# A change to a kernel

A Trainium2 kernel in raw Bass. Each change is traced through the code before it is run; then its result is given, and at the end why.

## The inputs

From the reference program:

~~~python
kernel_name = 'mk_xattn_ffn_d2_seqx_r8_f33ca8'
~~~

The reference program's inputs, by name, type and shape:

~~~text
x: float32 [4, 512, 128]
ctx_768: float32 [4, 77, 96]
mask_BxS_bf1: bool [4, 512]
mask_BxS2_bf1: bool [4, 77]
L0_xattn_Wq: float32 [128, 128]
L0_xattn_bq: float32 [128]
L0_xattn_Wk: float32 [96, 128]
L0_xattn_bk: float32 [128]
L0_xattn_Wv: float32 [96, 128]
L0_xattn_bv: float32 [128]
L0_xattn_Wo: float32 [128, 128]
L0_xattn_bo: float32 [128]
L0_ffn_Wr: float32 [128, 8]
L0_ffn_br: float32 [8]
L0_ffn_W1: float32 [8, 128, 512]
L0_ffn_b1: float32 [8, 512]
L0_ffn_W2: float32 [8, 512, 128]
L0_ffn_b2: float32 [8, 128]
L1_xattn_Wq: float32 [128, 128]
L1_xattn_Wk: float32 [96, 128]
L1_xattn_Wv: float32 [96, 128]
L1_xattn_W_film_in: float32 [128, 256]
L1_xattn_b_film_in: float32 [256]
L1_xattn_W_film_out: float32 [128, 256]
L1_xattn_b_film_out: float32 [256]
L1_xattn_g_norm_in: float32 [128]
L1_xattn_b_norm_in: float32 [128]
L1_xattn_g_norm_out: float32 [128]
L1_xattn_b_norm_out: float32 [128]
L1_xattn_g_ffn: float32 [128]
L1_xattn_b_ffn: float32 [128]
L1_xattn_W1: float32 [128, 512]
L1_xattn_b1: float32 [512]
L1_xattn_W2: float32 [512, 128]
L1_xattn_b2: float32 [128]
L1_xattn_log_dt: float32 [128]
L1_xattn_A_re: float32 [128, 64]
L1_xattn_A_im: float32 [128, 64]
L1_xattn_C_re: float32 [128, 64]
L1_xattn_C_im: float32 [128, 64]
L1_xattn_D_skip: float32 [128]
L1_xattn_mod_gate: float32 []
L1_ffn_rhs: float32 [128, 128]
~~~

## The kernel

This version passes the check below. Parts that the changes do not touch are left out, as marked.

~~~python
from contextlib import ExitStack
import numpy as np
import concourse.bass as bass
from concourse import mybir
ALU = mybir.AluOpType
ACT = mybir.ActivationFunctionType
AX = mybir.AxisListType.X
F32 = mybir.dt.float32
BF16 = mybir.dt.bfloat16
U8 = mybir.dt.uint8
P = 128
B, S, D = 4, 512, 128
T = S // P
NK, DK = 77, 96
H0, HD0 = 16, 8
HG = H0 // 2
GROWS = HG * HD0 + HG
VSTEP = GROWS + HD0
VWIDE = HG * VSTEP + GROWS // 4
HP = H0 // 2
H1, HD1 = 4, 32
PIECES = 6
QROWS = PIECES * HD0
MROWS = 2
SROWS = QROWS + MROWS
E8, HC = 8, 4
HID = HC * P
TOPR = 4
NS = 64
CA, CC = 16, 32
DH = 32
ND = D // DH
NB = 2
EPS = 1e-5
SCALE0 = float(HD0) ** -0.5
SCALE1 = 1.0 / float(np.sqrt(np.float32(HD1)))
PICKED = -(2.0 ** 127)
SENTINEL = 2.0 ** 127
MASKED = -1e30
ROUND = 12582912.0
TWO_PI, PI_ = 6.283185, 3.1415925
QMAX = 127.0
W_COLS = [("wq", 128), ("wo", 128), ("wr", 8), ("bq", 1), ("bk", 1), ("bv", 1), ("b1", E8 * HC)]
V_COLS = [("wq1", 128), ("w1f", HID), ("w2f", HID), ("b1f", HC), ("gf", 1), ("bf", 1)]
G_COLS = [("wfi", 256), ("wfo", 256), ("rhsT", 128), ("are", 128), ("aim", 128), ("cre", 128), ("cim", 128)]
C_COLS = [("ident", 128), ("spread", HG * HD0), ("sign", 1), ("cosoff", 1), ("sinoff", 1), ("p1sign", 1), ("cvec", CC), ("avec", CA)]
R_COLS = [("br", E8), ("b2f", D), ("go", D), ("bout", D), ("gate", 1)]
R2_COLS = [("bo", D), ("gi", D), ("bi", D), ("bfi", 2 * D), ("bfo", 2 * D), ("logdt", D), ("dskip", D)]
X_COLS = [("ctxT", B * NK), ("wk", 128), ("wv", 128), ("wk1", 128), ("wv1", 128)]
def offsets(cols):
    at, out = 0, {}
    for name, width in cols:
        out[name] = (at, at + width)
        at += width
    return out, at
def setup_steps():
    return [("setup_k", 0, 0), ("setup_v", 0, 0)]
def kernel_steps():
    out = [("setup_film", 0, b) for b in range(B)] + [("setup_rhs", 0, 0), ("kgen_base", 0, 0)]
    for dh in range(ND):
        out += [("kgen_tables", 0, dh), ("kgen_mm", 0, dh)]
    return out + [("kgen_dft", 0, 0), ("kgen_spec", 0, 0)]
def head_steps(b):
    out = [("ln_stats", b, "attn"), ("ln_apply", b, "attn"), ("norm_T", b, "attn"), ("q_proj", b, 0), ("q_split", b, 0),
           ("q_split", b, 1)]
    out += [("v_place", b, 0)]
    out += [("smax", b, t) for t in range(T)]
    out += [("smax_T", b, 0)]
    for h in range(H0 + 1):
        if h < H0:
            out.append(("score", b, h))
        if h >= 1:
            out.append(("pv", b, h - 1))
        if h == HG + 1:
            out.append(("attn_sum", b, 0))
    out += [("attn_sum", b, 1), ("attn_norm", b, 0), ("o_proj", b, 0), ("ln_stats", b, "moe"), ("ln_apply", b, "moe"),
            ("norm_T", b, "moe"), ("router", b, 0), ("route_exp", b, 0), ("route_w", b, 0), ("w_T", b, 0),
            ("b2_add", b, 0)]
    return out
def moe_steps(b):
    out = []
    for e in range(E8 + 1):
        for c in range(HC):
            if e < E8:
                out.append(("moe_up", b, (e, c)))
            if e >= 1:
                out.append(("moe_down", b, (e - 1, c)))
    return out
def text_steps(b):
    out = [("ln_stats", b, "text"), ("ln_apply", b, "text"), ("norm_T", b, "text"), ("text_q", b, 0)]
    for t in range(T + 1):
        for r in range(TOPR):
            if t < T:
                out.append(("topk", b, (t, r)))
            if t >= 1 and r == 1:
                out.append(("am_T", b, t - 1))
            if t >= 1 and r == 2:
                out.append(("film", b, t - 1))
        if t < T:
            out.append(("topw", b, t))
    return out
def tail_steps(b):
    out = [("dft", b, 0), ("spectrum", b, 0), ("idft", b, 0), ("s4_out", b, 0), ("ln_stats", b, "ffn"),
            ("ln_apply", b, "ffn"), ("norm_T", b, "ffn"), ("ffn_up", b, 0), ("ffn_down", b, 0),
            ("ln_stats", b, "out"), ("ln_apply", b, "out"), ("ln_stats", b, "quant"), ("ln_apply", b, "quant"),
            ("quant", b, 0), ("quant_T", b, 0), ("quant_mm", b, 0)]
    return out
ORDER = """
# ... lines 109 to 115 left out
"""
def needed(step, former):
    kind, b, i = step
    if kind == "smax":
        return [("q_split", b, 1)]
    if kind == "v_place":
        return [("pv", b - 1, H0 - 1)] if b >= 1 else [("setup_v", 0, 0)]
    if kind == "attn_sum":
        return [("pv", b, HG * (i + 1) - 1)]
    if kind == "smax_T":
        return [("smax", b, T - 1)]
    if kind == "score":
        return [("smax_T", b, 0)] + ([("pv", b, i - NPT)] if i >= NPT else [])
    if kind == "pv":
        return [("score", b, i), ("v_place", b, 0)]
    if kind == "norm_T" and i == "moe" and b >= 2:
        return [former, ("moe_down", b - 2, (E8 - 1, T - 1))]
    if kind == "moe_up":
        e, c = i
        out = [("norm_T", b, "moe")]
        if e == 0 and c == 0 and b == 0:
            out.append(("b2_add", b, 0))
        return out
    if kind == "moe_down":
        e, t = i
        return [("moe_up", b, (e, HC - 1)), ("b2_add", b, 0)]
    if kind == "ln_stats" and i == "text":
        return [("moe_down", b, (E8 - 1, T - 1))]
    if kind == "topk":
        t, r = i
        return [("text_q", b, 0)] if r == 0 else [former]
    if kind == "am_T":
        return [("topw", b, i)]
    if kind == "film":
        return [("am_T", b, i)] + ([("kgen_spec", 0, 0)] if b == 0 else [])
    if kind == "topw":
        return [("topk", b, (i, TOPR - 1))]
    if kind == "dft":
        return [("film", b, T - 1)] + ([former] if former is not None else [])
    if kind == "ln_apply" and i == "text" and b == 0:
        return [former, ("kgen_spec", 0, 0)]
    if kind == "kgen_base":
        return [former, ("smax_T", 0, 0)]
    if kind == "setup_film" and i == 0:
        return [("setup_v", 0, 0), ("q_split", 0, 1)]
    return [former] if former is not None else []
def plan():
    streams = {
        "H": iter(setup_steps() + [s for b in range(B) for s in head_steps(b)]),
        "O": iter([s for b in range(B) for s in tail_steps(b)]),
        "T": iter([s for b in range(B) for s in text_steps(b)]),
        "K": iter(kernel_steps()),
        "E": iter([s for b in range(B) for s in moe_steps(b)]),
    }
    out, done, former = [], set(), dict.fromkeys(streams)
    for run in ORDER.split():
        name = run[0]
        for _ in range(int(run[1:] or 1)):
            step = next(streams[name])
            assert all(x in done for x in needed(step, former[name])), step
            former[name] = step
            done.add(step)
            out.append(step)
    assert all(next(s, None) is None for s in streams.values())
    return out
FILLS = {"setup_k": 2, "setup_v": 4, "setup_film": 1, "setup_rhs": 2, "norm_T": 1, "q_proj": 1, "smax": 3, "smax_T": 1,
         "score": 1, "attn_norm": 1, "o_proj": 1, "router": 1, "w_T": 1, "b2_add": 1, "text_q": 1, "topk": 1, "am_T": 1, "film": 1,
         "dft": 2, "idft": 1, "ffn_up": HC, "ffn_down": 1, "quant_T": 1, "quant_mm": 1, "kgen_mm": 1, "kgen_dft": 2}
SIDE = 4
NPT = 2
def place_fills(order):
    count, held, at, where = [0] * SIDE, set(), 0, {}
    def take(key):
        nonlocal at
        while at % SIDE in held:
            at += 1
        bank = at % SIDE
        where[key] = (bank, count[bank])
        count[bank] += 1
        at += 1
        return bank
    for kind, b, i in order:
        if kind == "topk":
            if i[1] == 0:
                take((kind, b, i[0], 0))
            continue
        for n in range(FILLS.get(kind, 0)):
            take((kind, b, i, n))
        if kind == "pv" and i % HG == 0:
            held.add(take(("pv", b, 0, i // HG)))
        if kind == "attn_sum":
            held.discard(where[("pv", b, 0, i)][0])
    return where
G_DVE = (["ra0", "ra1", "ra2", "rf", "rf2", "rs", "ar", "ai", "u", "uk", "r", "u32a", "u32k", "u32", "a32", "om", "om2",
# ... lines 210 to 213 left out
G_POOL = (["f1", "f2", "f3", "f4", "b1", "b2", "b3", "b4", "b5", "b6", "m1", "m2"]
          + [(n, i) for i in range(ND) for n in ("m1", "m2", "t1", "t2", "t3", "t4", "tab")] + ["skip"])
GD = {name: n + 1 for n, name in enumerate(G_DVE)}
GP = {name: n + 1 for n, name in enumerate(G_POOL)}
def GA(i, n):
    return 4 + 5 * i + n
LN_KINDS = ["attn", "moe", "text", "ffn", "out", "quant"]
def recurrent_layers(nc, x, w1, w2, wpack, vpack, cpack, rpack, gpack, r2pack, xpack, dftf, dfti, b2, tmask, vmask, out):
    order = plan()
    FILL = place_fills(order)
# ... lines 224 to 230 left out
    with ExitStack() as ctx:
        def sb(name, shape, dt=F32):
            return ctx.enter_context(nc.sbuf_tensor(name, shape, dt))
        def sem(name):
            return ctx.enter_context(nc.semaphore(name))
        AREA = 11680
        area = sb("area", [P, AREA])
        taken = {"first": 0, "later": 0}
        def view(use, shape, dt=F32):
# ... lines 240 to 242 left out
            taken[use] += words
            assert taken[use] <= AREA, (use, taken)
            v = area[0:shape[0], a:a + words]
            if dt != F32:
# ... lines 247 to 252 left out
        W = sb("W", [P, WN])
        V = sb("V", [P, VN])
        C = sb("C", [P, CN])
        R = sb("R", [P, RN])
        W1 = sb("W1", [P, E8, HID])
        W2 = sb("W2", [P, E8, HC, D])
        FW = sb("FW", [P, 2, 4 * P])
        FI = sb("FI", [P, 4, 2 * P])
# ... lines 261 to 263 left out
        G = view("first", [P, GN])
        R2 = view("first", [P, R2N])
        def wc(name):
            return W[:, wcol[name][0]:wcol[name][1]]
        def vc(name):
            return V[:, vcol[name][0]:vcol[name][1]]
        def cc(name):
            return C[:, ccol[name][0]:ccol[name][1]]
        def rc(name):
            return R[:, rcol[name][0]:rcol[name][1]]
        def gc(name):
            return G[:, gcol[name][0]:gcol[name][1]]
        def r2c(name):
            return R2[:, r2col[name][0]:r2col[name][1]]
        def xc(name):
            return XC[:, xcol[name][0]:xcol[name][1]]
        X = sb("X", [P, B, T, D])
        st = {k: sb("st_" + k, [P, T, 6]) for k in LN_KINDS}
        mv = {k: sb("mv_" + k, [P, T, 2]) for k in LN_KINDS}
        ve = {k: sb("ve_" + k, [P, T]) for k in LN_KINDS}
        rstd = {k: sb("rstd_" + k, [P, T]) for k in LN_KINDS}
        xn_head, xn_tail = sb("xn_head", [P, T, D]), sb("xn_tail", [P, T, D])
        xnorm = {"attn": xn_head, "moe": xn_head, "ffn": xn_tail,
                 "out": sb("xn_out", [P, T, D]), "quant": xn_tail}
        xn_text = view("later", [P, 2, T, D])
        xnT = {"attn": sb("xT_head", [P, S]), "text": view("later", [P, S]), "ffn": sb("xT_tail", [P, S])}
        xnT_moe = sb("xnT_moe", [P, 2, S])
        minus_half = sb("minus_half", [P, T])
        KM = sb("KM", [P, 2, HP, B * NK], BF16)
        KA = sb("KA", [P, HP, B * NK], BF16)
        VS = sb("VS", [NK, B, D])
        VP = sb("VP", [NK, 2, VWIDE])
        bo2 = sb("bo2", [P, D])
        bqs = sb("bqs", [P, 1])
        qs = sb("qs", [P, S])
        qr = sb("qr", [P, S])
        Q3 = sb("Q3", [P, 3, S], BF16)
        QA = sb("QA", [P, HP, S], BF16)
        mx = sb("mx", [P, T, H0])
        m2 = sb("M2", [P, MROWS, S], BF16)
        M2 = m2[0:H0]
        ZR = [m2.rearrange("p a s -> p (a s)").bitcast(F32), xnT["attn"]]
        PT = sb("PT", [NK, NPT, S])
        OV = qs
        OT = qr
        R14 = sb("R14", [P, T, 14])
        RM = sb("RM", [P, T, 8])
        RR = sb("RR", [P, T, 14])
        RD = sb("RD", [P, T, E8])
        RE = sb("RE", [P, T, E8])
        RS = sb("RS", [P, T, E8])
        RZ = sb("RZ", [P, T])
        RZi = sb("RZi", [P, T])
        RW = sb("RW", [P, 2, T, E8])
        RWT = xnT["attn"][0:E8, :]
        HT = sb("HT", [P, 2, HC, S])
        KB = sb("KB", [P, B, H1, NK])
        VT = sb("VT", [P, B * NK])
        FF = sb("FF", [NK + 1, B, 4 * D])
        ones1 = sb("ones1", [1, P], BF16)
        VMb = sb("VMb", [1, B * NK], BF16)
        TM = sb("TM", [P, B * T])
        rvar = sb("rvar", [P, 5, T])
        xn4 = view("later", [P, T, D])
        QT = view("later", [P, S])
        TOP = sb("TOP", [P, 2, H1, TOPR, 8])
        TW = view("later", [P, H1, NK])
        TE = view("later", [P, 2, H1, NK])
        TZ = sb("TZ", [P, 2, 3, H1])
        AM = sb("AM", [P, 2, NK + 1])
        AMT = sb("AMT", [NK + 1, 2, P])
        FAB = view("later", [P, 2, 2 * D])
        FCD = view("later", [P, 2, T, 2 * D])
        XM = view("later", [P, T, D])
        XR = view("later", [P, 2, NB, D])
        XI = view("later", [P, 2, NB, D])
        YR = view("later", [P, 2, NB, D])
        YI = view("later", [P, 2, NB, D])
        KR = sb("KR", [P, 2, NB, D])
        KI = sb("KI", [P, 2, NB, D])
        KD = sb("KD", [P, 2, NB, D])
        Y2 = view("later", [P, T, D])
        GL = view("later", [P, HC, S])
# ... lines 347 to 360 left out
        FO = sb("FO", [P, T, D])
# ... lines 362 to 365 left out
        KT = view("first", [P, T, D])
        before = taken["first"]
# ... lines 368 to 375 left out
        XC = view("first", [DK, XN_])
# ... lines 377 to 381 left out
        FB = view("first", [1, 4 * D])
        VMf = view("first", [1, B * NK])
        ra = view("first", [P, 3])
        rf = view("first", [P, P])
        rq = view("first", [P, P], BF16)
        rsb = view("first", [P, P])
        moe_h = [ctx.enter_context(nc.psum_tensor(f"moe_h{i}", [P, 512], F32)) for i in range(2)]
        moe_y = [ctx.enter_context(nc.psum_tensor(f"moe_y{i}", [P, 512], F32)) for i in range(2)]
        side = [ctx.enter_context(nc.psum_tensor(f"side{i}", [P, 512], F32)) for i in range(SIDE)]
        side_full = [sem(f"side_full{i}") for i in range(SIDE)]
        side_read = [sem(f"side_read{i}") for i in range(SIDE)]
        x_in = [sem(f"x_in{b}") for b in range(B)]
        w_in, v_in, c_in, r_in, xc_in, dft_in, m_in = (sem(n) for n in (
            "w_in", "v_in", "c_in", "r_in", "xc_in", "dft_in", "m_in"))
        w1_in = [sem(f"w1_in{n}") for n in range(4)]
        w2_in = [sem(f"w2_in{n}") for n in range(4)]
        const_ready, zero_ready, ones_ready, qa_zero = (sem(n) for n in ("const_ready", "zero_ready", "ones_ready", "qa_zero"))
        k_ready, k_pieces, k_spread, ka_ready, va_ready = (sem(n) for n in (
            "k_ready", "k_pieces", "k_spread", "ka_ready", "va_ready"))
        v_bias, film_w, film_b, film_brow, tm_ready, rhs_q = (sem(n) for n in (
            "v_bias", "film_w", "film_b", "film_brow", "tm_ready", "rhs_q"))
        bqs_ready, v_placed, fab_ready = sem("bqs_ready"), sem("v_placed"), sem("fab_ready")
        ln_st = {k: sem("ln_st_" + k) for k in LN_KINDS}
        ln_mv = {k: sem("ln_mv_" + k) for k in LN_KINDS}
        ln_ve = {k: sem("ln_ve_" + k) for k in LN_KINDS}
        ln_rstd = {k: sem("ln_rstd_" + k) for k in LN_KINDS}
        ln_out = {k: sem("ln_out_" + k) for k in LN_KINDS}
        text_r = sem("text_r")
        q_hi, q_res, q_mid, q_low, q_spread = (sem(n) for n in ("q_hi", "q_res", "q_mid", "q_low", "q_spread"))
        m_hi, m_spread = sem("m_hi"), sem("m_spread")
        pv_done, rz_ready, xb_ready = sem("pv_done"), sem("rz_ready"), sem("xb_ready")
        r_sc, r_max, r_rep, r_diff, r_exp, r_sel, r_sum, r_inv, r_w = (sem(n) for n in (
            "r_sc", "r_max", "r_rep", "r_diff", "r_exp", "r_sel", "r_sum", "r_inv", "r_w"))
        moe_h_full, moe_h_ready, moe_y_full, moe_y_read = (sem(n) for n in (
            "moe_h_full", "moe_h_ready", "moe_y_full", "moe_y_read"))
        top_max, top_rep, top_diff, top_exp, top_sel, top_z, top_zi, top_w, top_acc = (sem(n) for n in (
            "top_max", "top_rep", "top_diff", "top_exp", "top_sel", "top_z", "top_zi", "top_w", "top_acc"))
        film_mul, xm_ready = sem("film_mul"), sem("xm_ready")
        y_a, yc_a = sem("y_a"), sem("yc_a")
        s4_a, s4_ready = sem("s4_a"), sem("s4_ready")
        x3b_ready = sem("x3b_ready")
        out_a, x5_ready = sem("out_a"), sem("x5_ready")
        q_amax, q_scale, q_inv, q_shift, q_int = (sem(n) for n in ("q_amax", "q_scale", "q_inv", "q_shift", "q_int"))
        out_ready, out_stored = sem("out_ready"), sem("out_stored")
        g_dve, g_act, g_pool = sem("g_dve"), sem("g_act"), sem("g_pool")
        ident = cc("ident")
        def bank(kind, b, i, n=0):
            return side[FILL[(kind, b, i, n)][0]]
        def free_for(pe, kind, b, i, n=0):
            k, m = FILL[(kind, b, i, n)]
            if m > 0:
                pe.wait_ge(side_read[k], m)
            return side[k], side_full[k]
        def filled(eng, kind, b, i, n=0):
            k, m = FILL[(kind, b, i, n)]
            eng.wait_ge(side_full[k], m + 1)
            return side[k], side_read[k]
        def emptied(eng, kind, b, i, n=0):
            k, m = FILL[(kind, b, i, n)]
            eng.wait_ge(side_read[k], m + 1)
        def setup_used(eng):
            eng.wait_ge(k_spread, 16 * 2 * PIECES)
            eng.wait_ge(film_brow, 16 * B)
            for b in range(B):
                emptied(eng, "setup_film", 0, b)
            for n in range(2):
                emptied(eng, "setup_rhs", 0, 0, n)
        def normed(kind, b):
            return xn_text[:, b % 2] if kind == "text" else xnorm[kind][:]
        def pv_used(eng, b, h):
            if h % HG == HG - 1:
                k, m = FILL[("pv", b, 0, h // HG)]
                eng.wait_ge(side_full[k], m + 1)
            else:
                eng.wait_ge(pv_done, b * (H0 - 2) + h + 1 - h // HG)
        block = ctx.enter_context(nc.Block())
        @block.sync
        def _(sp):
# ... lines 460 to 466 left out
            for n, piece, rows in ((1, 0, (0, 1, 2)), (2, 1, (3, 4)), (3, 2, (5,))):
# ... lines 468 to 470 left out
                for p in rows:
                    for u in range(2):
                        r0 = 64 * u + HD0 * p
                        sp.dma_start(KM[r0:r0 + HD0, u, :, :], K3[64 * u:64 * u + 64, piece, :]).then_inc(k_spread, 16)
            sp.dma_start(V[:], vpack).then_inc(v_in, 16)
            sp.dma_start(G, gpack).then_inc(v_in, 16)
# ... lines 477 to 479 left out
            for kind, b, i in order:
# ... lines 481 to 486 left out
                if kind == "q_split":
                    for ready, piece, rows in (((q_hi, 0, (0, 3, 5)),), ((q_mid, 1, (1, 4)), (q_low, 2, (2,))))[i]:
                        sp.wait_ge(ready, b + 1)
                        for p in rows:
                            for u in range(2):
                                r0 = 64 * u + HD0 * p
                                sp.dma_start(QA[r0:r0 + HD0, :, :], Q3[64 * u:64 * u + 64, piece, :]).then_inc(q_spread, 16)
                if kind == "smax_T":
                    sp.wait_ge(m_hi, b + 1)
# ... lines 496 to 518 left out
        def _(pe):
            def transpose4(kind, b, i, src, ready, width=P):
                dst, full = free_for(pe, kind, b, i)
                ready()
                for t in range(T):
                    mm = pe.transpose(dst[0:width, t * P:(t + 1) * P], src(t), ident)
                mm.then_inc(full, 1)
            for kind, b, i in order:
# ... lines 527 to 577 left out
                    def maxima_ready():
                        for t in range(T):
                            for n in range(3):
                                emptied(pe, "smax", b, t, n)
# ... lines 582 to 590 left out
                if kind == "pv":
# ... lines 592 to 596 left out
                    emptied(pe, "score", b, i)
                    mm = pe.matmul(dst[0:GROWS, :], VP[:, g, GROWS * h:GROWS * (h + 1)], PT[:, i % NPT, :],
                                   start=(h == 0), stop=(h == HG - 1))
                    mm.then_inc(side_full[FILL[("pv", b, 0, g)][0]] if h == HG - 1 else pv_done, 1)
# ... lines 601 to 745 left out
        def _(act):
            for kind, b, i in order:
# ... lines 748 to 775 left out
                if kind == "norm_T":
                    src, read = filled(act, kind, b, i)
                    if i == "moe":
                        if b >= 2:
                            act.wait_ge(moe_h_full, HC * E8 * (b - 1))
                        act.activation(xnT_moe[:, b % 2, :], src[:], ACT.Copy).then_inc(read, 1)
                    elif i == "ffn":
                        act.activation(xnT["ffn"][:], src[:], ACT.Identity, bias=vc("bf"), scale=vc("gf")).then_inc(read, 1)
                    else:
                        act.activation(xnT[i][:], src[:], ACT.Copy).then_inc(read, 1)
                if kind == "q_proj":
                    src, read = filled(act, kind, b, i)
                    if b == 0:
                        act.wait_ge(bqs_ready, 1)
                    act.activation(qs[:], src[:], ACT.Identity, bias=bqs[:], scale=SCALE0).then_inc(read, 1)
                if kind == "q_split" and i == 0:
                    emptied(act, "q_proj", b, 0)
                    if b >= 1:
                        act.wait_ge(q_spread, 16 * 2 * PIECES * b)
                    act.activation(Q3[:, 0, :], qs[:], ACT.Copy).then_inc(q_hi, 1)
                if kind == "q_split" and i == 1:
                    act.wait_ge(q_res, b + 1)
                    act.activation(Q3[:, 1, :], qr[:], ACT.Copy).then_inc(q_mid, 1)
                if kind == "smax_T":
                    src, _ = filled(act, kind, b, i)
                    if b >= 1:
                        act.wait_ge(m_spread, 16 * 2 * MROWS * b)
                    act.activation(M2[:, 0, :], src[0:H0, :], ACT.Copy).then_inc(m_hi, 1)
                if kind == "score":
                    src, read = filled(act, kind, b, i)
                    n = b * H0 + i
                    if i >= NPT:
                        pv_used(act, b, i - NPT)
                    elif b >= 1:
                        pv_used(act, b - 1, H0 - NPT + i)
                    act.activation(PT[:, i % NPT, :], src[0:NK, :], ACT.Exp).then_inc(read, 1)
                if kind == "attn_sum":
                    src, read = filled(act, "pv", b, 0, i)
                    act.wait_ge(rz_ready, 2 * b + i + 1)
                    act.activation(OV[64 * i:64 * i + 64, :], src[0:64, :], ACT.Copy).then_inc(read, 1)
                if kind == "route_exp":
                    act.wait_ge(r_diff, b + 1)
                    act.activation(RE[:], RD[:], ACT.Exp).then_inc(r_exp, 1)
                if kind == "w_T":
                    src, read = filled(act, kind, b, i)
                    act.activation(RWT[:], src[0:E8, :], ACT.Copy).then_inc(read, 1)
                if kind == "moe_up":
                    e, c = i
                    m = b * E8 + e
                    n = m * HC + c
                    act.wait_ge(moe_h_full, n + 1)
                    if c == 0 and m >= 2:
                        act.wait_ge(moe_y_full, m - 1)
                    act.activation(HT[:, m % 2, c, :], moe_h[n % 2][:], ACT.Relu,
                                   bias=wc("b1")[:, e * HC + c:e * HC + c + 1]).then_inc(moe_h_ready, 1)
                if kind == "text_q":
                    src, read = filled(act, kind, b, i)
                    act.activation(QT[:], src[:], ACT.Copy, scale=SCALE1).then_inc(read, 1)
                if kind == "topk" and i[1] == 0:
                    n = b * T + i[0]
                    act.wait_ge(top_diff, n + 1)
                    act.activation(TE[:, n % 2], TE[:, n % 2], ACT.Exp).then_inc(top_exp, 1)
                if kind == "am_T":
                    src, read = filled(act, kind, b, i)
# ... lines 840 to 857 left out
                if kind == "kgen_base":
                    act.wait_ge(r_in, 32)
                    act.activation(dt_[:], r2c("logdt"), ACT.Exp).then_inc(g_act, 1)
                    act.wait_ge(g_dve, GD["ar"])
                    act.activation(ga["th"][:], ga["ar"][:], ACT.Tanh, scale=0.5).then_inc(g_act, 1)
# ... lines 863 to 865 left out
                if kind == "kgen_tables":
                    act.wait_ge(g_dve, GD["x", i])
                    act.activation(G1b[:], G1b[:], ACT.Sin, scale=TWO_PI).then_inc(g_act, 1)
                    act.wait_ge(g_dve, GD["y", i])
                    act.activation(G1c[:], G1c[:], ACT.Sin, scale=TWO_PI).then_inc(g_act, 1)
                    act.wait_ge(g_dve, GD["e2", i])
                    act.activation(G2b[:], G2b[:], ACT.Sin, scale=TWO_PI).then_inc(g_act, 1)
                    act.wait_ge(g_pool, GP["m1", i])
                    act.activation(G1d[:], G1d[:], ACT.Exp).then_inc(g_act, 1)
                    act.wait_ge(g_pool, GP["m2", i])
                    act.activation(G2c[:], G2c[:], ACT.Exp).then_inc(g_act, 1)
                if kind == "kgen_mm":
                    src, read = filled(act, kind, b, i)
                    v = src[0:CC, :].rearrange("c (d q s) -> c s q d", q=T, s=CA // T)
                    for s in range(CA // T):
                        ins = act.activation(KT[CC * s:CC * (s + 1), :, DH * i:DH * (i + 1)], v[:, s, :, :], ACT.Copy)
                    ins.then_inc(read, 1)
        @block.vector
        def _(dve):
            nc.vector.memset(KM[:], 0.0).then_inc(zero_ready, 1)
            dve.wait_ge(zero_ready, 1)
            nc.vector.memset(KB[:], 0.0).then_inc(zero_ready, 1)
            dve.memset(R14[:, :, E8:14], SENTINEL).then_inc(const_ready, 1)
            dve.memset(minus_half[:], -0.5).then_inc(const_ready, 1)
            dve.memset(AM[:, :, NK:NK + 1], 1.0).then_inc(const_ready, 1)
            dve.memset(ones1[:], 1.0).then_inc(const_ready, 1)
            dve.memset(KA[32:64], 1.0).then_inc(ones_ready, 1)
            dve.memset(KA[96:128], 1.0).then_inc(ones_ready, 1)
            def replaced(b, t, r, h):
                if r == 0 and h == H1 - 1:
                    emptied(dve, "topk", b, t)
                else:
                    dve.wait_ge(top_rep, (b * T + t) * (TOPR * H1 - 1) + r * H1 + h + (r == 0))
            def gelem(name, ins):
                ins.then_inc(g_dve, 1)
                dve.wait_ge(g_dve, GD[name])
            for kind, b, i in order:
                if kind == "setup_k":
                    dve.wait_ge(w_in, 16)
                    dve.tensor_copy(bvb[:], wc("bv").broadcast_to((P, P))).then_inc(v_bias, 1)
                    dve.wait_ge(k_pieces, 1)
                    dve.tensor_tensor(kr[:], kf[:], K3[:, 0, :], ALU.subtract).then_inc(k_ready, 1)
                    dve.wait_ge(k_ready, 1)
                    dve.tensor_copy(K3[:, 1, :], kr[:]).then_inc(k_pieces, 1)
                    dve.wait_ge(k_pieces, 2)
                    dve.tensor_tensor(K3[:, 2, :], kr[:], K3[:, 1, :], ALU.subtract).then_inc(k_pieces, 1)
                if kind == "setup_v":
                    src, read = filled(dve, kind, b, i, 2)
                    dve.wait_ge(r_in, 32)
                    dve.tensor_tensor(bo2[:], src[:, 0:D], r2c("bo"), ALU.add).then_inc(read, 1)
                if kind == "q_split" and i == 0:
                    dve.wait_ge(q_hi, b + 1)
                    if b >= 1:
                        dve.wait_ge(q_mid, b)
                    dve.tensor_tensor(qr[:], qs[:], Q3[:, 0, :], ALU.subtract).then_inc(q_res, 1)
                if kind == "q_split" and i == 1:
                    dve.wait_ge(q_mid, b + 1)
# ... lines 923 to 928 left out
                if kind == "ln_stats":
# ... lines 930 to 950 left out
                    dve.wait_ge(ln_mv[i], b + 1)
                    dve.tensor_scalar(ve[i][:], mv[i][:, :, 1], EPS, None, ALU.add).then_inc(ln_ve[i], 1)
                if kind == "ln_apply":
                    src = {"attn": X[:, b], "moe": X[:, b], "text": X[:, b], "ffn": X3b[:], "out": X4[:],
# ... lines 955 to 1063 left out
                if kind == "topw":
# ... lines 1065 to 1082 left out
                    for h in range(H1):
                        if h == 0:
                            dve.tensor_scalar(AM[:, a, 0:NK], TE[:, a, h, :], TZ[:, a, 2, h:h + 1], None, ALU.mult)\
                               .then_inc(top_acc, 1)
                        else:
# ... lines 1088 to 1095 left out
                    def bc(k, c, dist):
                        return k[:, c, dist:dist + 1, :].broadcast_to((P, NB, D))
# ... lines 1098 to 1146 left out
                if kind == "quant_T":
                    src, read = filled(dve, kind, b, i)
                    dve.tensor_scalar(qbT[:], src[:, 0:S // 2].bitcast(BF16), -QMAX, None, ALU.max).then_inc(read, 1)
                if kind == "quant_mm":
                    src, read = filled(dve, kind, b, i)
# ... lines 1152 to 1161 left out
                if kind == "setup_rhs":
# ... lines 1163 to 1169 left out
                    gelem("rs", dve.tensor_copy(rsb[:], ra[:, 1:2].broadcast_to((P, P))))
                    dve.tensor_scalar(rq[:], rf[:], -QMAX, None, ALU.max).then_inc(rhs_q, 1)
                if kind == "kgen_base":
                    g = {k: v[:] for k, v in ga.items()}
                    dve.wait_ge(v_in, 32)
                    dve.wait_ge(g_pool, GP["b6"])
                    dve.wait_ge(g_act, 1)
                    gelem("ar", dve.tensor_tensor(g["ar"], dt_[:], gc("are"), ALU.mult))
                    gelem("ai", dve.tensor_tensor(g["ai"], dt_[:], gc("aim"), ALU.mult))
                    gelem("u", dve.tensor_scalar(g["un"], g["ai"], 0.15915494309189535, None, ALU.mult))
                    gelem("uk", dve.tensor_scalar(g["uk"], g["un"], ROUND, ROUND, ALU.add, ALU.subtract))
                    gelem("r", dve.tensor_tensor(g["r"], g["un"], g["uk"], ALU.subtract))
                    gelem("u32a", dve.tensor_scalar(g["t1"], g["r"], float(CC), None, ALU.mult))
                    gelem("u32k", dve.tensor_scalar(g["t2"], g["t1"], ROUND, ROUND, ALU.add, ALU.subtract))
                    gelem("u32", dve.tensor_tensor(g["u32"], g["t1"], g["t2"], ALU.subtract))
                    gelem("a32", dve.tensor_scalar(g["a32"], g["ar"], float(CC), None, ALU.mult))
                    dve.wait_ge(g_act, 2)
                    gelem("om", dve.tensor_scalar(g["om"], g["th"], -1.0, 1.0, ALU.mult, ALU.add))
# ... lines 1188 to 1190 left out
                    gelem("cb1", dve.scalar_tensor_tensor(g["cb1"], g["sh"], -2.0, g["sh"], ALU.mult, ALU.mult))
                    gelem("cb", dve.tensor_scalar(g["cb"], g["cb1"], 1.0, None, ALU.add))
                    gelem("nr0", dve.tensor_tensor(g["nr"], g["em"], g["cb"], ALU.mult))
                    gelem("nr", dve.tensor_tensor(g["nr"], g["nr"], g["cb1"], ALU.add))
# ... lines 1195 to 1209 left out
                    gelem("c3", dve.tensor_tensor(g["t3"], g["t1"], g["t2"], ALU.subtract))
                    gelem("p1", dve.tensor_scalar(g["p1"], g["t3"], cc("p1sign"), None, ALU.mult))
                    gelem("c4", dve.tensor_tensor(g["t1"], gc("cre"), g["zi"], ALU.mult))
                    gelem("c5", dve.tensor_tensor(g["t2"], gc("cim"), g["zr"], ALU.mult))
                    gelem("c6", dve.tensor_tensor(g["t3"], g["t1"], g["t2"], ALU.add))
                    gelem("p2", dve.tensor_scalar(g["p2"], g["t3"], -2.0, None, ALU.mult))
                if kind == "kgen_tables":
                    ds = slice(DH * i, DH * (i + 1))
# ... lines 1218 to 1226 left out
                    gelem(("y0", i), dve.tensor_tensor(G1a[:], u32, av, ALU.mult))
                    gelem(("x1", i), dve.tensor_scalar(G1b[:], G1a[:], cc("cosoff"), None, ALU.add))
                    gelem(("x2", i), dve.tensor_scalar(G2a[:, :, 0:CA], G1b[:], ROUND, ROUND, ALU.add, ALU.subtract))
                    gelem(("x", i), dve.tensor_tensor(G1b[:], G1b[:], G2a[:, :, 0:CA], ALU.subtract))
                    gelem(("y1", i), dve.tensor_scalar(G1c[:], G1a[:], cc("sinoff"), None, ALU.add))
                    gelem(("y2", i), dve.tensor_scalar(G2a[:, :, 0:CA], G1c[:], ROUND, ROUND, ALU.add, ALU.subtract))
                    gelem(("y", i), dve.tensor_tensor(G1c[:], G1c[:], G2a[:, :, 0:CA], ALU.subtract))
                    gelem(("e0", i), dve.tensor_tensor(G2b[:], r1, cv, ALU.mult))
                    gelem(("e1", i), dve.tensor_scalar(G2b[:], G2b[:], cc("cosoff"), None, ALU.add))
                    gelem(("e3", i), dve.tensor_scalar(G2a[:], G2b[:], ROUND, ROUND, ALU.add, ALU.subtract))
                    gelem(("e2", i), dve.tensor_tensor(G2b[:], G2b[:], G2a[:], ALU.subtract))
                if kind == "kgen_spec":
                    for n, dst in enumerate((KR, KI)):
                        src, read = filled(dve, "kgen_dft", 0, 0, n)
                        dve.tensor_copy(dst[:].rearrange("p c k d -> p (c k d)"), src[:]).then_inc(read, 1)
                        emptied(dve, "kgen_dft", 0, 0, n)
                        gelem(("ks", n), dve.scalar_tensor_tensor(dst[:, :, 1, :], dst[:, :, 0, :], cc("sign"), dst[:, :, 1, :],
                                                                  ALU.mult, ALU.add))
                    gelem("kd", dve.tensor_copy(KD[:], KR[:]))
                    gelem("kd0", dve.tensor_copy(KD[0:1, 0], KI[0:1, 0]))
                    gelem("spec", dve.memset(KI[0:1, 0], 0.0))
        @block.gpsimd
        def _(pool):
            def gelem(name, ins):
                ins.then_inc(g_pool, 1)
                pool.wait_ge(g_pool, GP[name])
            pool.memset(QA[:], 0.0).then_inc(qa_zero, 1)
            pool.memset(VP[:], 0.0).then_inc(va_ready, 1)
            pool.wait_ge(va_ready, 1)
            for g in range(2):
                v = VP[:, g, 64:64 + HG * (GROWS + 1)].rearrange("p (h w) -> p h w", w=GROWS + 1)
                pool.memset(v[:, :, 0:1], 1.0).then_inc(va_ready, 1)
            for kind, b, i in order:
                if kind == "ln_stats":
                    pool.wait_ge(ln_ve[i], b + 1)
                    if kind == "ln_stats" and i == "attn" and b == 0:
                        pool.wait_ge(const_ready, 2)
                    pool.tensor_tensor(rstd[i][:], ve[i][:], minus_half[:], ALU.pow).then_inc(ln_rstd[i], 1)
                    if i == "text":
                        pool.wait_ge(ln_rstd[i], b + 1)
                        pool.tensor_tensor(rvar[:, 0, :], rstd[i][:], rstd[i][:], ALU.mult).then_inc(text_r, 1)
                        pool.wait_ge(text_r, 5 * b + 1)
                        pool.tensor_tensor(rvar[:, 1, :], rvar[:, 0, :], mv[i][:, :, 1], ALU.mult).then_inc(text_r, 1)
                        pool.wait_ge(text_r, 5 * b + 2)
                        pool.tensor_scalar(rvar[:, 2, :], rvar[:, 1, :], EPS, None, ALU.add).then_inc(text_r, 1)
                        pool.wait_ge(text_r, 5 * b + 3)
                        pool.tensor_tensor(rvar[:, 3, :], rvar[:, 2, :], minus_half[:], ALU.pow).then_inc(text_r, 1)
                        pool.wait_ge(text_r, 5 * b + 4)
                        pool.tensor_tensor(rvar[:, 4, :], rvar[:, 3, :], rstd[i][:], ALU.mult).then_inc(text_r, 1)
                if kind == "v_place":
                    if b == 0:
                        pool.wait_ge(va_ready, 3)
                        emptied(pool, "setup_v", 0, 0, 0)
                    else:
                        pv_used(pool, b - 1, H0 - 1)
                    for g in range(2):
                        v = VP[:, g, 0:HG * VSTEP].rearrange("p (h w) -> p h w", w=VSTEP)
                        ins = pool.tensor_copy(v[:, :, 0:HD0],
                                               VS[:, b, 64 * g:64 * g + 64].rearrange("p (h d) -> p h d", h=HG))
                    ins.then_inc(v_placed, 1)
                if kind == "attn_norm":
                    if b == 0:
                        emptied(pool, "setup_v", 0, 0, 2)
                    pool.wait_ge(ln_out["attn"], b + 1)
                    pool.tensor_tensor(X[:, b], X[:, b], bo2[:].unsqueeze(1).broadcast_to((P, T, D)), ALU.add)\
                        .then_inc(xb_ready, 1)
                if kind == "film":
                    n = b * T + i
                    pool.wait_ge(fab_ready, n + 1)
                    pool.wait_ge(ln_out["text"], 2 * (b + 1))
                    if b >= 1 and i == 0:
                        for q in range(2):
                            emptied(pool, "dft", b - 1, 0, q)
                    pool.tensor_tensor(XM[:, i, :], xn4[:, i, :], FAB[:, i % 2, 0:D], ALU.mult).then_inc(film_mul, 1)
                    pool.wait_ge(film_mul, n + 1)
                    pool.tensor_tensor(XM[:, i, :], XM[:, i, :], FAB[:, i % 2, D:2 * D], ALU.add).then_inc(xm_ready, 1)
                if kind == "spectrum":
                    emptied(pool, "dft", b, 0, 0)
                    emptied(pool, "dft", b, 0, 1)
                    if b == 0:
                        pool.wait_ge(g_dve, GD["spec"])
                    def bc(k, c, dist):
                        return k[:, c, dist:dist + 1, :].broadcast_to((P, NB, D))
                    if b >= 1:
                        k, m = FILL[("idft", b - 1, 0, 0)]
                        pool.wait_ge(side_full[k], m + 1)
# ... lines 1313 to 1323 left out
                if kind == "setup_film" and i == 0:
                    pool.wait_ge(v_in, 32)
                    pool.wait_ge(r_in, 32)
                    gate = rc("gate")
                    gelem("f1", pool.tensor_scalar(WFs[:, 2 * D:4 * D], gc("wfo"), gate, None, ALU.mult))
                    gelem("f2", pool.tensor_scalar(WFs[:, 0:2 * D], gc("wfi"), gate, None, ALU.mult))
                    gelem("f3", pool.tensor_tensor(ga["ea"][:], WFs[:, 0:D], r2c("bi"), ALU.mult))
                    gelem("f4", pool.tensor_tensor(WFs[:, D:2 * D], WFs[:, D:2 * D], ga["ea"][:], ALU.add))
# ... lines 1332 to 1338 left out
                    gelem("b1", pool.tensor_scalar(FB[:, 0:D], fi[:, 0:D], g1, 1.0, ALU.mult, ALU.add))
                    gelem("b2", pool.tensor_scalar(FB[:, D:2 * D], fi[:, D:2 * D], g1, None, ALU.mult))
                    gelem("b3", pool.tensor_scalar(FB[:, 2 * D:3 * D], fo[:, 0:D], g1, 1.0, ALU.mult, ALU.add))
                    gelem("b4", pool.tensor_scalar(FB[:, 3 * D:4 * D], fo[:, D:2 * D], g1, None, ALU.mult))
                    gelem("b5", pool.tensor_tensor(ga["un"][0:1, :], FB[:, 0:D], bi, ALU.mult))
                    gelem("b6", pool.tensor_tensor(FB[:, D:2 * D], FB[:, D:2 * D], ga["un"][0:1, :], ALU.add))
# ... lines 1345 to 1377 left out
def kernel(**inputs):
    import concourse.bacc as bacc
    from concourse.bass_utils import run_bass_kernel_spmd
    a = {k: np.asarray(v) for k, v in inputs.items()}
    def col(v):
        return v.reshape(-1, P).T
    def twice(m):
        return np.concatenate([m.T, m.T], 0)
    def parity(m):
        return m.reshape(-1, HP, 2, HD0).transpose(0, 2, 3, 1).reshape(-1, D)
    wpack = np.concatenate([parity(a["L0_xattn_Wq"]), a["L0_xattn_Wo"], a["L0_ffn_Wr"], col(parity(a["L0_xattn_bq"])),
                            col(parity(a["L0_xattn_bk"])), col(a["L0_xattn_bv"]), col(a["L0_ffn_b1"])], 1)
# ... lines 1390 to 1402 left out
    L = 4 * P
# ... lines 1404 to 1414 left out
    top = p < NS
    spread = (p[:, None] - HG * HD0 == np.arange(HG * HD0)[None] // HD0)
    cpack = np.concatenate([np.eye(P), spread, np.where(p % 2, -1.0, 1.0)[:, None], np.where(top, 0.25, 0.0)[:, None],
                            np.where(top, 0.0, 0.25)[:, None], np.where(top, 2.0, -2.0)[:, None],
                            np.tile(np.arange(CC), (P, 1)), np.tile(np.arange(CA), (P, 1))], 1).astype(np.float32)
    ins = {"x": a["x"], "w1": a["L0_ffn_W1"], "w2": a["L0_ffn_W2"], "wpack": wpack, "vpack": vpack, "cpack": cpack,
# ... lines 1421 to 1425 left out
    for name, v in ins.items():
        v = np.ascontiguousarray(v)
        arrays["in_" + name] = v
        args.append(nc.dram_tensor("in_" + name, v.shape, mybir.dt.from_np(v.dtype), kind="ExternalInput").ap())
    args.append(nc.dram_tensor("out_dram", (B, S, D), F32, kind="ExternalOutput").ap())
# ... lines 1431 to 1434 left out
~~~

## The check

Each version is built for the chip and then run in the instruction-level simulator with its race detector on. The run must end, and the outputs must be finite and agree with the reference within bounds. A version can fail by a data race, a semaphore race, a deadlock, NaN or inf, wrong values, a read of memory that it has not written, or a refusal by the build. The simulator fills memory that was never written with NaN and refuses most reads of bytes that still belong to an earlier tile.

## Change 1, to the kernel above

~~~diff
--- before.py
+++ after.py
@@ -159,24 +159,26 @@
     if kind == "setup_film" and i == 0:
         return [("setup_v", 0, 0), ("q_split", 0, 1)]
     return [former] if former is not None else []
+def streams():
+    return {
+        "H": setup_steps() + [s for b in range(B) for s in head_steps(b)],
+        "O": [s for b in range(B) for s in tail_steps(b)],
+        "T": [s for b in range(B) for s in text_steps(b)],
+        "K": kernel_steps(),
+        "E": [s for b in range(B) for s in moe_steps(b)],
+    }
 def plan():
-    streams = {
-        "H": iter(setup_steps() + [s for b in range(B) for s in head_steps(b)]),
-        "O": iter([s for b in range(B) for s in tail_steps(b)]),
-        "T": iter([s for b in range(B) for s in text_steps(b)]),
-        "K": iter(kernel_steps()),
-        "E": iter([s for b in range(B) for s in moe_steps(b)]),
-    }
-    out, done, former = [], set(), dict.fromkeys(streams)
+    left = {name: iter(steps) for name, steps in streams().items()}
+    out, done, former = [], set(), dict.fromkeys(left)
     for run in ORDER.split():
         name = run[0]
         for _ in range(int(run[1:] or 1)):
-            step = next(streams[name])
+            step = next(left[name])
             assert all(x in done for x in needed(step, former[name])), step
             former[name] = step
             done.add(step)
             out.append(step)
-    assert all(next(s, None) is None for s in streams.values())
+    assert all(next(steps, None) is None for steps in left.values())
     return out
 FILLS = {"setup_k": 2, "setup_v": 4, "setup_film": 1, "setup_rhs": 2, "norm_T": 1, "q_proj": 1, "smax": 3, "smax_T": 1,
          "score": 1, "attn_norm": 1, "o_proj": 1, "router": 1, "w_T": 1, "b2_add": 1, "text_q": 1, "topk": 1, "am_T": 1, "film": 1,
@@ -292,7 +294,7 @@
         KM = sb("KM", [P, 2, HP, B * NK], BF16)
         KA = sb("KA", [P, HP, B * NK], BF16)
         VS = sb("VS", [NK, B, D])
-        VP = sb("VP", [NK, 2, VWIDE])
+        VP = sb("VP", [P, 2, VWIDE])
         bo2 = sb("bo2", [P, D])
         bqs = sb("bqs", [P, 1])
         qs = sb("qs", [P, S])
@@ -303,7 +305,7 @@
         m2 = sb("M2", [P, MROWS, S], BF16)
         M2 = m2[0:H0]
         ZR = [m2.rearrange("p a s -> p (a s)").bitcast(F32), xnT["attn"]]
-        PT = sb("PT", [NK, NPT, S])
+        PT = sb("PT", [P, NPT, S])
         OV = qs
         OT = qr
         R14 = sb("R14", [P, T, 14])
@@ -410,6 +412,7 @@
         q_hi, q_res, q_mid, q_low, q_spread = (sem(n) for n in ("q_hi", "q_res", "q_mid", "q_low", "q_spread"))
         m_hi, m_spread = sem("m_hi"), sem("m_spread")
         pv_done, rz_ready, xb_ready = sem("pv_done"), sem("rz_ready"), sem("xb_ready")
+        pt_zero = sem("pt_zero")
         r_sc, r_max, r_rep, r_diff, r_exp, r_sel, r_sum, r_inv, r_w = (sem(n) for n in (
             "r_sc", "r_max", "r_rep", "r_diff", "r_exp", "r_sel", "r_sum", "r_inv", "r_w"))
         moe_h_full, moe_h_ready, moe_y_full, moe_y_read = (sem(n) for n in (
@@ -808,7 +811,9 @@
                         pv_used(act, b, i - NPT)
                     elif b >= 1:
                         pv_used(act, b - 1, H0 - NPT + i)
-                    act.activation(PT[:, i % NPT, :], src[0:NK, :], ACT.Exp).then_inc(read, 1)
+                    elif i == 0:
+                        act.wait_ge(pt_zero, 1)
+                    act.activation(PT[0:NK, i % NPT, :], src[0:NK, :], ACT.Exp).then_inc(read, 1)
                 if kind == "attn_sum":
                     src, read = filled(act, "pv", b, 0, i)
                     act.wait_ge(rz_ready, 2 * b + i + 1)
@@ -891,6 +896,7 @@
             dve.memset(ones1[:], 1.0).then_inc(const_ready, 1)
             dve.memset(KA[32:64], 1.0).then_inc(ones_ready, 1)
             dve.memset(KA[96:128], 1.0).then_inc(ones_ready, 1)
+            dve.memset(PT[64:P], 0.0).then_inc(pt_zero, 1)
             def replaced(b, t, r, h):
                 if r == 0 and h == H1 - 1:
                     emptied(dve, "topk", b, t)
@@ -1281,7 +1287,7 @@
                         pv_used(pool, b - 1, H0 - 1)
                     for g in range(2):
                         v = VP[:, g, 0:HG * VSTEP].rearrange("p (h w) -> p h w", w=VSTEP)
-                        ins = pool.tensor_copy(v[:, :, 0:HD0],
+                        ins = pool.tensor_copy(v[0:NK, :, 0:HD0],
                                                VS[:, b, 64 * g:64 * g + 64].rearrange("p (h d) -> p h d", h=HG))
                     ins.then_inc(v_placed, 1)
                 if kind == "attn_norm":
~~~

### Trace

1. The diff, hunk by hunk.
   - `streams()` is lifted out of `plan()`, whose local iterators are now `left`.
   - `VP` goes from `[NK, 2, VWIDE]` to `[P, 2, VWIDE]`.
   - `PT` goes from `[NK, NPT, S]` to `[P, NPT, S]`.
   - There is a new semaphore `pt_zero`.
   - ScalarE in `score`: a new branch waits on `pt_zero`, and the Exp writes `PT[0:NK, ...]`.
   - VectorE prologue: `dve.memset(PT[64:P], 0.0)` increments `pt_zero`.
   - GpSimd `v_place`: the destination is cut to `v[0:NK, :, 0:HD0]`.

2. Does the plan change? `left` holds the keys H, O, T, K, E with the same lists in the same order. `next(left[name])` consumes them as before, and `former` is keyed from `left`. The closing assert tests `next(steps, None) is None` on the same iterators, since the dict is built once and kept. `order`, and so `FILL` and every bank count, comes out identical. This is a pure refactor.

3. Space. `VP` takes 2 x 658 words per partition and `PT` takes 2 x 512 words per partition, before and after. Only the partition count grew, and an SBUF tensor with fewer partitions already reserves its bytes on all 128. Nothing grows per partition. Semaphores: the printed list sums to about 127, one more is 128, and the Trainium skill's overview page gives 256 per core. No refusal is seen here.

4. The unchanged matmul now means something else: `pe.matmul(dst[0:GROWS, :], VP[:, g, GROWS * h:GROWS * (h + 1)], PT[:, i % NPT, :], ...)`. The stationary operand is [128, 72] and the moving operand [128, 512], both fp32 and both starting at partition 0. The contraction lengths agree at 128. The output is 72 partitions by 512 fp32, one bank, as before. Legal. The question becomes what rows 77 to 127 of each operand hold.

5. Rows 77..127 of `VP`. `pool.memset(VP[:], 0.0)` follows the new shape and covers 128 partitions and all 2 x 658 words. After `va_ready` reaches 1, `v[:, :, 0:1]` is set to 1.0 on all 128 partitions. With GROWS = 72 the ones sit at columns 64 + 73h: 64 for h = 0, 356 for h = 4 (72*4 + 68), 575 for h = 7 (72*7 + 71). The view ends at 64 + 8*73 = 648, within 658. So rows 77..127 hold zeros and one column of ones per head. They are finite, but the ones are not neutral: a ones column against non-zero `PT` rows would inflate the softmax sum. The result therefore depends on `PT` rows 77..127 being exactly zero.

6. Rows 77..127 of `PT`. `dve.memset(PT[64:P], 0.0)` writes partitions 64..127, both slots, all 512 columns. Does anything later write rows 77 and up? The Exp writes `PT[0:NK, i % NPT, :]`, rows 0..76, in every trip. No printed line writes `PT` elsewhere. The extra terms are 0*0 and 1*0, so each head's 64 + 8 rows keep their sums. Rows 64..76 are zeroed and then must be overwritten by the Exp, so order matters there.

7. Order of memset and Exp. Trip b = 0, i = 0: `i >= NPT` is false, `b >= 1` is false, `elif i == 0` runs `act.wait_ge(pt_zero, 1)`, then the Exp writes slot 0. Is slot 1 left unguarded at b = 0, i = 1? No branch fires, but the ScalarE stream has already passed the wait at i = 0, and the single memset covers both slots before its increment. Nothing behind that wait in the stream can start before it. At i = 2, `pv_used(act, 0, 0)` runs, also later in the stream. At b = 1, i = 0 the second branch waits for head 14 of batch 0; at b = 3, i = 15 the first branch waits for head 13 of batch 3. The write-after-write on rows 64..76 is ordered on every trip.

8. Does TensorE see the zeros in rows 77..127, which the Exp does not write? Before each pv stands `emptied(pe, "score", b, i)`. That count is the increment attached to the Exp, and the Exp of b = 0, i = 0 could start only after `pt_zero`, which fires on completion of the memset. So memset, then Exp, then `side_read`, then matmul is a chain through completions. For i = 1 the chain runs from the second Exp, issued behind the same wait. Later trips inherit it. No write to those rows follows, so no write-after-read arises.

9. Does TensorE see the `VP` rows that `v_place` no longer touches? At b = 0 the pool waits `va_ready` at 3 (one full memset plus two ones memsets), then copies and increments `v_placed`. The GPSIMD page of the Trainium skill warns that the Q7 cores are not ordered by program order. Partitions 80..127 belong to cores 5..7, which the old shape did not use; but the wait is on completions, and completion requires all eight cores. So the copies start after rows 77..127 have landed. The TensorE wait ahead of the pv matmul lies in left-out lines; the diff does not alter them, and any wait there on `v_placed` carries the memsets with it.

10. Shapes of `v_place`. `v` is 128 partitions by 8 by 80 and `v[0:NK, :, 0:HD0]` is 77 x 8 x 8. `VS[:, b, 64 * g:64 * g + 64]` rearranged is 77 x 8 x 8. They match; leaving out the cut would have failed, and it is present. The destination offset 80h puts head h at window column 8h, so the ones at 64 + 73h survive. Rows 77..127 stay as memset. The same holds at b = 3.

11. The new memset's neighbours. It follows `dve.memset(KA[96:128], 1.0)` and touches a different tensor. It starts at partition 64 and spans 64, has no input, and writes fp32 to SBUF. VectorE reaches it after only its own `zero_ready` wait, which its first memset meets, so `pt_zero` always fires and ScalarE cannot wait for ever. `pt_zero` has one incrementer and one waiter, value 1, and is never cleared in printed lines.

12. NaN. Every row of both operands has a writer before the first read: `PT` 0..76 by Exp, 77..127 by the VectorE memset; `VP` wholly by the pool memset. The PSUM group (`start` at h == 0, `stop` at h == 7) is unchanged, as is the row-to-head mapping.

13. Weighing. The riskiest new access is the matmul's read of `PT` rows 77..127 at b = 0, where `VP` holds ones. It is closed by `act.wait_ge(pt_zero, 1)` ahead of the first Exp, together with `emptied(pe, "score", b, i)`. The refactor, the cut destination and the semaphore all close. No fault was found; the forecast is a pass, with slight doubt left for the undisplayed TensorE lines.

Verdict before the run: it passes the check (chance of passing: 94 in 100).

### Result

The version passed the check. It also gave the right result on a Trainium2 chip.

## Why change 1 passed

A near version failed with a data race:

~~~text
RaceCondition: Serialization hazard (Pool instruction with Q7 core 4 writing SBUF partitions 64-79 then Pool instruction with Q7 core 0 writing SBUF partitions 64-79): the earlier instruction is Pool instruction #6 and engine Pool is only synchronized with Pool instructions through #4 when the current instruction issues; two Q7 cores both reading, or both writing, the same 16 SBUF partitions at the same time can corrupt data and hang the Pool engine (seen on trn2 hardware). Make the Pool engine wait for the earlier instruction's completion before it issues the current one.
Earlier instruction:
[cut]
~~~

From that version to this one:

~~~diff
--- before.py
+++ after.py
@@ -897,4 +897,5 @@
             dve.memset(KA[32:64], 1.0).then_inc(ones_ready, 1)
             dve.memset(KA[96:128], 1.0).then_inc(ones_ready, 1)
+            dve.memset(PT[64:P], 0.0).then_inc(pt_zero, 1)
             def replaced(b, t, r, h):
                 if r == 0 and h == H1 - 1:
@@ -1258,5 +1259,4 @@
             pool.memset(QA[:], 0.0).then_inc(qa_zero, 1)
             pool.memset(VP[:], 0.0).then_inc(va_ready, 1)
-            pool.memset(PT[64:P], 0.0).then_inc(pt_zero, 1)
             pool.wait_ge(va_ready, 1)
             for g in range(2):
~~~

The version holds because the zeros in `PT` rows 77 to 127 exist before the first matmul over 128 rows, and because VectorE, not Pool, writes them. `VP` carries a ones column in those rows, so the softmax sums need `PT` to be exactly zero there. `dve.memset(PT[64:P], 0.0).then_inc(pt_zero, 1)`, `act.wait_ge(pt_zero, 1)` and `emptied(pe, "score", b, i)` chain memset, Exp and matmul by completions.

The near version put that memset on Pool, between `pool.memset(VP[:], 0.0)` and `pool.wait_ge(va_ready, 1)`. The Q7 cores count from an operand's start partition. Core 4 of a memset starting at 0 therefore writes partitions 64-79, and core 0 of one starting at 64 writes the same 16. The message reports exactly that pair of cores, with Pool synchronized only through #4 while the earlier instruction is #6. The later instruction, with core 0 on partitions 64-79, is the `PT` memset: it starts at partition 64, and moving it off Pool removes the fault. The earlier one is likely the `VP` memset, issued just before it; the names were cut. The two tensors differ, so no byte overlap is needed: the rule, from the message, is that two cores must not both read, or both write, one group of 16 partitions at the same time.

With the memset on VectorE, the printed Pool prologue holds only memsets starting at partition 0, where each core keeps its own partitions. The version also gave the right result on the chip.

The trace in hindsight. The forecast was right. Steps 7 and 8 decided it, with steps 5 and 6 showing why the rows must be zero. The recount agrees: 127 semaphores plus one, `VWIDE` 658, ones at columns 64, 356 and 575, view end 648.

Step 11 checked the new memset's VectorE neighbours, but did not ask why that engine is safe where Pool was not. Step 9 treated Pool core order only for the `VP` writes and `v_place`, without the start-partition map. The near version's hazard was thus not named.

Step 9 also rested on TensorE waits that are left out. The pass supports the ordering it assumed for this program.

To carry over. When adding a memset that starts at a partition other than 0, check which engine runs it.
